# A change to a kernel

A Trainium2 kernel in raw Bass. Each change is traced through the code before it is run; then its result is given, and at the end why.

## The inputs

From the reference program:

~~~python
kernel_name = 'mk_dlrm_tower_d1_rec_r8_313ef2'
~~~

The reference program's inputs, by name, type and shape:

~~~text
r_dense_features: float32 [512, 128]
ids: int32 [512, 26]
tbl_0: float32 [1000, 128]
tbl_1: float32 [125000, 128]
tbl_2: float32 [1000, 128]
tbl_3: float32 [1250, 128]
tbl_4: float32 [1000, 128]
tbl_5: float32 [1250, 128]
tbl_6: float32 [1000, 128]
tbl_7: float32 [12500, 128]
tbl_8: float32 [12500, 128]
tbl_9: float32 [1250, 128]
tbl_10: float32 [1000, 128]
tbl_11: float32 [12500, 128]
tbl_12: float32 [1000, 128]
tbl_13: float32 [12500, 128]
tbl_14: float32 [1250, 128]
tbl_15: float32 [1000, 128]
tbl_16: float32 [1000, 128]
tbl_17: float32 [1000, 128]
tbl_18: float32 [1000, 128]
tbl_19: float32 [1000, 128]
tbl_20: float32 [12500, 128]
tbl_21: float32 [1000, 128]
tbl_22: float32 [12500, 128]
tbl_23: float32 [1000, 128]
tbl_24: float32 [1250, 128]
tbl_25: float32 [1250, 128]
W_top1: float32 [607, 512]
b_top1: float32 [512]
W_top2: float32 [512, 256]
b_top2: float32 [256]
W_top3: float32 [256, 1]
~~~

## The kernel

This version passes the check below. Lines that stand in the diff are not repeated here, as marked.

~~~python
import concourse.bass as bass
from concourse import mybir
from contextlib import ExitStack
P = 128
BATCH, D = 512, 128
TABLES = 26
TILES = BATCH // P
FEATURES = TABLES + 1
SLOTS = 32
H1, H2 = 512, 256
ONEHOT_TABLES = (0, 2, 4, 6, 10, 12)
GATHERED_TABLES = tuple(f for f in range(TABLES) if f not in ONEHOT_TABLES)
SLOT_TABLE = ONEHOT_TABLES + GATHERED_TABLES
N_ONEHOT, N_GATHERED = len(ONEHOT_TABLES), len(GATHERED_TABLES)
TABLE_ROWS = 1024
ROW_BLOCKS = TABLE_ROWS // P
TURN = 4
TURNS = -(-N_GATHERED // TURN)
# ... lines 19 to 46 stand in the diff
    return "scalar"
def drains(step):
    upto = RING[: RING.index(step) + 1]
    return sum(drained_by(s) == drained_by(step) for s in upto)
def dlrm_tower(nc, dense, ids, ids_rows, tables, onehot_tables, w1_dense, w1_pairs, w2, w3, b1, b2,
               identity, row_numbers, row_pick, out):
    f32, f32r, f16, i32 = (mybir.dt.float32, mybir.dt.float32r, mybir.dt.float16, mybir.dt.int32)
    ALU = mybir.AluOpType
    ACT = mybir.ActivationFunctionType
    ctx = ExitStack()
    with ctx:
        def sb(name, shape, dt):
            return ctx.enter_context(nc.sbuf_tensor(name, shape, dt))
        def psum(name, shape):
            return ctx.enter_context(nc.psum_tensor(name, shape, f32))
        def sem(name):
            return ctx.enter_context(nc.semaphore(name))
        ids_sb = sb("ids_sb", [P, TILES, TABLES], i32)
        ids_int = sb("ids_int", [N_ONEHOT, BATCH], i32)
        ids_half = sb("ids_half", [N_ONEHOT, BATCH], f16)
# ... lines 67 to 103 stand in the diff
        cleared = sem("cleared")
        ids_half_ready = sem("ids_half_ready")
        hi_ready = sem("hi_ready")
        lo_ready = sem("lo_ready")
        onehot_ready = sem("onehot_ready")
        wd_ready = sem("wd_ready")
# ... lines 110 to 121 stand in the diff
        y_filled = sem("y_filled")
        y_ready = sem("y_ready")
        block = ctx.enter_context(nc.Block())
        def tile(t):
            return slice(t * P, (t + 1) * P)
        def turned(q):
# ... lines 128 to 182 stand in the diff
        def _(pe):
            def take_bank(step):
                n = RING.index(step)
                if n >= 2:
                    pe.wait_ge(drained[drained_by(RING[n - 2])], drains(RING[n - 2]))
                return ring[n % 2]
            for step in STEPS:
                kind = step[0]
                if kind == "dense":
                    bank = take_bank(step)
                    pe.wait_ge(dense_landed, 32)
                    for t in range(TILES):
                        last = nc.tensor.transpose(bank[:, tile(t)], dense_sb[:, t, :], ident[:])
                    last.then_inc(ring_filled, 1)
                elif kind == "ids":
                    i = step[1]
                    bank = take_bank(step)
                    if i == 0:
                        pe.wait_ge(ids_half_ready, 1)
                    nc.tensor.matmul(bank[:], pick[:, i, :], ids_half[:], start=True, stop=True).then_inc(ring_filled, 1)
# ... lines 203 to 212 stand in the diff
                elif kind == "turn":
                    _, t, q = step
                    bank = take_bank(step)
                    if q == 0 and t == 0:
# ... lines 217 to 267 stand in the diff
                        pe.wait_ge(y_ready, t)
                    for m in range(H2 // P):
                        for k in range(H1 // P):
                            last = nc.tensor.matmul(h2_ps[:, tile(m)], w2_sb[:, k, tile(m)], h1[:, k, :],
                                                    start=(k == 0), stop=(k == H1 // P - 1))
                    last.then_inc(h2_filled, 1)
                else:
                    t = step[1]
                    pe.wait_ge(h2_scalar, t + 1)
                    pe.wait_ge(h2_vector, t + 1)
                    for k in range(H2 // P):
                        last = nc.tensor.matmul(y_ps, w3_sb[:, k:k + 1], h2[:, k, :],
                                                start=(k == 0), stop=(k == H2 // P - 1))
# ... lines 281 to 331 stand in the diff
                    if t >= 1:
                        act.wait_ge(y_filled, t)
# ... lines 334 to 340 stand in the diff
                                         y_ps.rearrange("p (s g) -> p s g", s=QUADS), ACT.Copy).then_inc(y_ready, 1)
# ... lines 342 to 394 stand in the diff
                    if t >= 1:
                        dve.wait_ge(y_filled, t)
                    for m in range(H2 // P):
                        last = nc.vector.tensor_scalar(h2[HIGH, m, :], h2_ps[HIGH, tile(m)], b2_sb[HIGH, m:m + 1], 0.0,
                                                       ALU.add, ALU.max)
                    last.then_inc(h2_vector, 1)
def layouts(inputs):
    import numpy as np
    def array(name):
        return np.ascontiguousarray(inputs[name])
    w1 = array("W_top1")
    w1_pairs = np.zeros((QUADS, SLOTS, K_TILES, H1), w1.dtype)
    feature = [0] + [1 + f for f in SLOT_TABLE]
    first = {}
    row = D
    for f in range(FEATURES):
        for g in range(f + 1, FEATURES):
            first[f, g] = row
            row += 1
    for c in range(1, FEATURES):
        for r in range(c):
            a, b = sorted((feature[r], feature[c]))
            w1_pairs[(c - 1) % QUADS, r, (c - 1) // QUADS] = w1[first[a, b]]
    onehot_tables = np.zeros((N_ONEHOT, TABLE_ROWS, D), w1.dtype)
    for i, f in enumerate(ONEHOT_TABLES):
        table = array(f"tbl_{f}")
        onehot_tables[i, :len(table)] = table
    ids = array("ids")
    out = {
# ... lines 424 to 432 stand in the diff
        "b2": np.ascontiguousarray(array("b_top2").reshape(H2 // P, P).T),
        "identity": np.eye(P, dtype=np.float32),
        "row_numbers": np.arange(TABLE_ROWS, dtype=np.float32).reshape(P, ROW_BLOCKS),
        "row_pick": np.repeat(np.eye(N_ONEHOT, dtype=np.float16)[:, :, None], P, axis=2),
    }
    for f in GATHERED_TABLES:
        out[f"tbl_{f}"] = array(f"tbl_{f}")
    return out
def kernel(**inputs):
    import numpy as np
    import concourse.bacc as bacc
    from concourse.bass_utils import run_bass_kernel_spmd
    nc = bacc.Bacc("TRN2", target_bir_lowering=False, num_devices=1)
    arrays, aps = {}, {}
    for name, a in layouts(inputs).items():
        arrays[f"in_{name}"] = a
        aps[name] = nc.dram_tensor(f"in_{name}", a.shape, mybir.dt.from_np(a.dtype), kind="ExternalInput").ap()
    out = nc.dram_tensor("out", (1, BATCH), mybir.dt.float32, kind="ExternalOutput").ap()
    tables = {f: aps.pop(f"tbl_{f}") for f in GATHERED_TABLES}
    dlrm_tower(nc, tables=tables, out=out, **aps)
    result = run_bass_kernel_spmd(nc, [arrays], core_ids=[0])
    return result.results[0]["out"].reshape(BATCH, 1)
~~~

## The check

Each version is built for the chip and then run in the instruction-level simulator with its race detector on. The run must end, and the outputs must be finite and agree with the reference within bounds. A version can fail by a data race, a semaphore race, a deadlock, NaN or inf, wrong values, a read of memory that it has not written, or a refusal by the build. The simulator fills memory that was never written with NaN and refuses most reads of bytes that still belong to an earlier tile. The race detector takes semaphore waits and drains, with what follows from them, as order. Queue order serves between TensorE's matmuls and transposes, except in the row-tile case below; on another engine it does not order a compute instruction's write after an earlier compute instruction's read, whatever the distance. It also counts as data races, when nothing orders them, two engines on one PSUM bank and 32-partition quadrant, reads included; two matmuls from different row tiles of one tiling mode into one bank and quadrant; and two Pool instructions in which different Q7 cores both read or both write the same 16 partitions, the cores being counted from each operand's start partition. A wait on an engine's compute instruction covers its earlier compute instructions. Most reads of SBUF or PSUM bytes last written under another tensor's name are refused, padding included.

## Change 1, to the kernel above

~~~diff
--- before.py
+++ after.py
@@ -19,28 +19,36 @@
 COLUMNS = FEATURES - 1
 LOW, HIGH = slice(0, 64), slice(64, 128)
 QUADS = 4
-GROUPS = P // QUADS // 2
+CHUNKS = 4
+GROUPS = P // QUADS // CHUNKS
 K_TILES = -(-COLUMNS // QUADS)
+PAIR_ROWS = COLUMNS
+GRAM_ROWS = (QUADS - 1) * SLOTS + PAIR_ROWS
 SPLIT_RING = 2
+WIDE = ROW_BLOCKS * D
+W_STAGES = -(-K_TILES * H1 // WIDE)
+STAGES = N_ONEHOT + W_STAGES + 1
 def columns_of(j):
     return len(range(j, COLUMNS, QUADS))
 def schedule():
-    steps = [("dense",), ("ids", 0)]
+    steps = [("ids", 0), ("dense",)]
     for i in range(N_ONEHOT):
         if i + 1 < N_ONEHOT:
             steps.append(("ids", i + 1))
         steps.append(("onehot", i))
+    steps += [("split_w", n) for n in range(W_STAGES + 1)]
     steps += [("turn", 0, q) for q in range(TURNS)]
     for t in range(TILES):
         ahead = [("turn", t + 1, q) for q in range(TURNS)] if t + 1 < TILES else []
-        for own in (("gram", t, 0), ("gram", t, 1), ("layer1", t), ("layer2", t), ("layer3", t)):
-            steps.append(own)
+        steps += [("gram", t, c) for c in range(CHUNKS)]
+        for own in (("layer1", t), ("turn_h1", t), ("layer2", t), ("layer3", t)):
             if ahead:
                 steps.append(ahead.pop(0))
+            steps.append(own)
         steps += ahead
     return steps
 STEPS = schedule()
-RING = [s for s in STEPS if s[0] in ("dense", "ids", "onehot", "turn")]
+RING = [s for s in STEPS if s[0] in ("dense", "ids", "onehot", "turn", "turn_h1")]
 def drained_by(step):
     if step[0] == "turn" and step[2] % 2 == 1:
         return "vector"
@@ -67,37 +75,40 @@
         pick = sb("pick", [N_ONEHOT, N_ONEHOT, P], f16)
         ident = sb("ident", [P, P], f32)
         row_no = sb("row_no", [P, ROW_BLOCKS], f32)
-        dense_sb = sb("dense_sb", [P, TILES, D], f32)
-        rows = sb("rows", [P, TILES, N_GATHERED, D], f32)
-        table_sb = sb("table_sb", [P, SPLIT_RING, ROW_BLOCKS, D], f32)
+        rows = sb("rows", [P, 2, N_GATHERED, D], f32)
+        staged = sb("staged", [P, SPLIT_RING, WIDE], f32)
         table_hi = sb("table_hi", [P, SPLIT_RING, ROW_BLOCKS, D], f32r)
         table_lo = sb("table_lo", [P, SPLIT_RING, ROW_BLOCKS, D], f32r)
         ids_bc = sb("ids_bc", [P, 2, BATCH], f16)
         onehot = sb("onehot", [P, 2, ROW_BLOCKS, BATCH], f32r)
         eT = sb("eT", [P, BATCH, SLOTS], f32)
         denseT = sb("denseT", [P, TILES, QUADS, P // QUADS], f32)
-        pairs = sb("pairs", [P, 2, K_TILES, QUADS, P // QUADS], f32)
-        wd2 = sb("wd2", [P, 2, H1], f32)
+        pairs = sb("pairs", [P, K_TILES, QUADS, P // QUADS], f32)
+        denseT_hi = sb("denseT_hi", [P, TILES, P], f32r)
+        denseT_lo = sb("denseT_lo", [P, TILES, P], f32r)
+        pairs_hi = sb("pairs_hi", [P, K_TILES, QUADS, P // QUADS], f32r)
+        pairs_lo = sb("pairs_lo", [P, K_TILES, QUADS, P // QUADS], f32r)
         wd = sb("wd", [P, H1], f32)
-        wp = sb("wp", [P, K_TILES, H1], f32)
+        w1_hi = sb("w1_hi", [P, K_TILES + 1, H1], f32r)
+        w1_lo = sb("w1_lo", [P, K_TILES + 1, H1], f32r)
         w2_sb = sb("w2_sb", [P, H1 // P, H2], f32)
         w3_sb = sb("w3_sb", [P, H2 // P], f32)
         b1_sb = sb("b1_sb", [P, H1 // P], f32)
         b2_sb = sb("b2_sb", [P, H2 // P], f32)
+        h1_rows = sb("h1_rows", [P, H1], f32)
+        dense_sb = h1_rows[:].rearrange("p (t d) -> p t d", t=TILES)
         h1 = sb("h1", [P, H1 // P, P], f32)
         h2 = sb("h2", [P, H2 // P, P], f32)
-        y = sb("y", [1, BATCH], f32)
+        y = ids_int[0:1, :].bitcast(f32)
         ring = [psum(f"ring{n}", [P, 512]) for n in range(2)]
-        gram = psum("gram", [P, GROUPS, P])
-        h1_ps = psum("h1_ps", [P, H1 // P, P])
+        gram = psum("gram", [P, 2, GROUPS, P])
+        h1_ps = psum("h1_ps", [P, H1])
         h2_ps = psum("h2_ps", [P, 512])
         y_ps = h2_ps[0:1, H2:H2 + P]
         ids_landed = sem("ids_landed")
         id_rows_landed = sem("id_rows_landed")
         dense_landed = sem("dense_landed")
-        table_landed = [sem(f"table_landed{n}") for n in range(SPLIT_RING)]
-        wd_landed = sem("wd_landed")
-        w1_landed = sem("w1_landed")
+        stage_landed = [sem(f"stage_landed{n}") for n in range(SPLIT_RING)]
         mlp_landed = sem("mlp_landed")
         rows_landed = [[sem(f"rows_landed{t}_{q}") for q in range(TURNS)] for t in range(TILES)]
         out_written = sem("out_written")
@@ -110,12 +121,14 @@
         ring_filled = sem("ring_filled")
         drained = {"scalar": sem("drained_scalar"), "vector": sem("drained_vector")}
         dense_copied = sem("dense_copied")
+        dense_lo_ready = sem("dense_lo_ready")
         gram_filled = sem("gram_filled")
         pairs_scalar = sem("pairs_scalar")
         pairs_vector = sem("pairs_vector")
+        pairs_hi_ready = sem("pairs_hi_ready")
+        pairs_lo_ready = sem("pairs_lo_ready")
         h1_filled = sem("h1_filled")
-        h1_scalar = sem("h1_scalar")
-        h1_vector = sem("h1_vector")
+        h1_copied = sem("h1_copied")
         h2_filled = sem("h2_filled")
         h2_scalar = sem("h2_scalar")
         h2_vector = sem("h2_vector")
@@ -128,55 +141,74 @@
             return range(q * TURN, min((q + 1) * TURN, N_GATHERED))
         def drain_target(step):
             if step[0] == "dense":
-                return eT[:, :, 0], BATCH
+                return eT[:, :, 0]
             if step[0] == "onehot":
-                return eT[:, :, 1 + step[1]], BATCH
+                return eT[:, :, 1 + step[1]]
             _, t, q = step
             slot = 1 + N_ONEHOT + q * TURN
             n = len(turned(q))
-            return eT[:, tile(t), slot:slot + n].rearrange("p b f -> p f b"), n * P
+            return eT[:, tile(t), slot:slot + n].rearrange("p b f -> p f b")
         def drain_source(step):
             bank = ring[RING.index(step) % 2]
             if step[0] == "turn":
                 n = len(turned(step[2]))
                 return bank[:, 0:n * P].rearrange("p (f b) -> p f b", f=n)
             return bank[:, 0:BATCH]
-        def pairs_parts(t, half, s, j):
+        def groups(c):
+            return slice(c * GROUPS, (c + 1) * GROUPS)
+        def pairs_parts(c, s, j):
             n = columns_of(j)
-            at = slice(half * GROUPS, (half + 1) * GROUPS)
             first = s * COLUMNS + j
-            src = gram[32 * s:32 * s + 32, :, first:first + QUADS * (n - 1) + 1:QUADS]
-            return (pairs[32 * j:32 * j + 32, t % 2, 0:n, s, at], src.rearrange("p g k -> p k g"))
+            src = gram[SLOTS * s:SLOTS * s + PAIR_ROWS, c % 2, :, first:first + QUADS * (n - 1) + 1:QUADS]
+            return pairs[SLOTS * j:SLOTS * j + PAIR_ROWS, 0:n, s, groups(c)], src.rearrange("p g k -> p k g")
+        def chunk_of(part, c):
+            return part[:, :, :, groups(c)]
+        def stage_parts(n):
+            slot = n % SPLIT_RING
+            if n < N_ONEHOT:
+                return (staged[:, slot].rearrange("p (k d) -> p k d", d=D), table_hi[:, slot], table_lo[:, slot])
+            if n == STAGES - 1:
+                return wd[:], w1_hi[:, K_TILES], w1_lo[:, K_TILES]
+            k = slice((n - N_ONEHOT) * (WIDE // H1), min((n - N_ONEHOT + 1) * (WIDE // H1), K_TILES))
+            size = k.stop - k.start
+            return (staged[:, slot, 0:size * H1].rearrange("p (k m) -> p k m", m=H1), w1_hi[:, k], w1_lo[:, k])
+        def stage_source(n):
+            if n < N_ONEHOT:
+                return onehot_tables[n]
+            if n == STAGES - 1:
+                return w1_dense
+            at = (n - N_ONEHOT) * WIDE
+            return w1_pairs[:, at:min(at + WIDE, K_TILES * H1)]
         @block.sync
         def _(sp):
             sp.dma_start(ids_sb[:], ids.rearrange("(t p) f -> p t f", p=P)).then_inc(ids_landed, 16)
             sp.dma_start(ids_int[:], ids_rows).then_inc(id_rows_landed, 16)
             sp.dma_start(pick[:], row_pick).then_inc(id_rows_landed, 16)
             sp.dma_start(row_no[:], row_numbers).then_inc(id_rows_landed, 16)
-            for i in range(min(SPLIT_RING, N_ONEHOT)):
-                sp.dma_start(table_sb[:, i], onehot_tables[i]).then_inc(table_landed[i], 16)
-                if i == 0:
-                    sp.dma_start(dense_sb[:], dense.rearrange("(t p) d -> p t d", p=P)).then_inc(dense_landed, 16)
+            for n in range(STAGES):
+                if n >= SPLIT_RING:
+                    sp.wait_ge(lo_ready, n - SPLIT_RING + 1)
+                source = stage_source(n)
+                sp.dma_start(staged[:, n % SPLIT_RING, 0:source.shape[1]], source).then_inc(stage_landed[n % SPLIT_RING], 16)
+                if n == 0:
+                    sp.dma_start(dense_sb, dense.rearrange("(t p) d -> p t d", p=P)).then_inc(dense_landed, 16)
                     sp.dma_start(ident[:], identity).then_inc(dense_landed, 16)
-            sp.dma_start(wd2[:], w1_dense).then_inc(wd_landed, 16)
-            for i in range(SPLIT_RING, N_ONEHOT):
-                sp.wait_ge(lo_ready, i - SPLIT_RING + 1)
-                sp.dma_start(table_sb[:, i % SPLIT_RING], onehot_tables[i]).then_inc(table_landed[i % SPLIT_RING], 16)
-            sp.dma_start(wp[:], w1_pairs).then_inc(w1_landed, 16)
             sp.dma_start(w2_sb[:], w2).then_inc(mlp_landed, 16)
             sp.dma_start(w3_sb[:], w3).then_inc(mlp_landed, 16)
             sp.dma_start(b1_sb[:], b1).then_inc(mlp_landed, 16)
             sp.dma_start(b2_sb[:], b2).then_inc(mlp_landed, 16)
             sp.wait_ge(y_ready, TILES)
-            sp.dma_start(out, y[:]).then_inc(out_written, 16)
+            sp.dma_start(out, y).then_inc(out_written, 16)
             sp.wait_ge(out_written, 16)
         @block.gpsimd
         def _(pool):
             pool.wait_ge(ids_landed, 16)
             for t in range(TILES):
                 for g, f in enumerate(GATHERED_TABLES):
+                    if t >= 2 and g % TURN == 0:
+                        pool.wait_ge(ring_filled, RING.index(("turn", t - 2, g // TURN)) + 1)
                     nc.gpsimd.indirect_dma_start(
-                        rows[:, t, g, :], None, tables[f],
+                        rows[:, t % 2, g, :], None, tables[f],
                         bass.IndirectOffsetOnAxis(ap=ids_sb[:, t, f:f + 1], axis=0),
                     ).then_inc(rows_landed[t][g // TURN], 16)
         @block.tensor
@@ -203,10 +235,11 @@
                 elif kind == "onehot":
                     i = step[1]
                     bank = take_bank(step)
-                    pe.wait_ge(lo_ready, i + 1)
-                    for k in range(ROW_BLOCKS):
-                        pe.wait_ge(onehot_ready, i * ROW_BLOCKS + k + 1)
-                        for n, part in enumerate((table_hi, table_lo)):
+                    for n, (part, ready) in enumerate(((table_hi, hi_ready), (table_lo, lo_ready))):
+                        pe.wait_ge(ready, i + 1)
+                        for k in range(ROW_BLOCKS):
+                            if n == 0:
+                                pe.wait_ge(onehot_ready, i * ROW_BLOCKS + k + 1)
                             last = nc.tensor.matmul(bank[:], part[:, i % SPLIT_RING, k, :], onehot[:, i % 2, k, :],
                                                     start=(k == 0 and n == 0), stop=(k == ROW_BLOCKS - 1 and n == 1))
                     last.then_inc(ring_filled, 1)
@@ -217,51 +250,55 @@
                         pe.wait_ge(dense_landed, 32)
                     pe.wait_ge(rows_landed[t][q], 16 * len(turned(q)))
                     for n, g in enumerate(turned(q)):
-                        last = nc.tensor.transpose(bank[:, n * P:(n + 1) * P], rows[:, t, g, :], ident[:])
+                        last = nc.tensor.transpose(bank[:, n * P:(n + 1) * P], rows[:, t % 2, g, :], ident[:])
                     last.then_inc(ring_filled, 1)
                 elif kind == "gram":
-                    _, t, half = step
-                    if half == 0:
+                    _, t, c = step
+                    if c == 0:
                         pe.wait_ge(cleared, 2)
                         for who in ("scalar", "vector"):
-                            mine = [s for s in RING if drained_by(s) == who and not (s[0] == "turn" and s[1] > t)]
-                            pe.wait_ge(drained[who], drains(mine[-1]))
-                    chunk = 2 * t + half
-                    if chunk >= 1:
-                        pe.wait_ge(pairs_scalar, chunk)
-                        pe.wait_ge(pairs_vector, chunk)
+                            slots = [s for s in RING if s[0] in ("dense", "onehot") or s[:2] == ("turn", t)]
+                            pe.wait_ge(drained[who], max(drains(s) for s in slots if drained_by(s) == who))
+                    chunk = CHUNKS * t + c
+                    if chunk >= 2:
+                        pe.wait_ge(pairs_scalar, chunk - 1)
+                        pe.wait_ge(pairs_vector, chunk - 1)
                     for g in range(GROUPS):
-                        b = t * P + (half * GROUPS + g) * QUADS
+                        b = t * P + (c * GROUPS + g) * QUADS
                         last = nc.tensor.matmul(
-                            gram[:, g, 0:QUADS * COLUMNS],
-                            eT[:, b:b + QUADS, :].rearrange("p b f -> p (b f)"),
+                            gram[0:GRAM_ROWS, c % 2, g, 0:QUADS * COLUMNS],
+                            eT[:, b:b + QUADS, :].rearrange("p b f -> p (b f)")[:, 0:GRAM_ROWS],
                             eT[:, b:b + QUADS, 1:FEATURES], start=True, stop=True)
                     last.then_inc(gram_filled, 1)
                 elif kind == "layer1":
                     t = step[1]
                     if t == 0:
-                        pe.wait_ge(w1_landed, 16)
-                        pe.wait_ge(wd_ready, 1)
-                        pe.wait_ge(dense_copied, 1)
-                    pe.wait_ge(pairs_scalar, 2 * t + 2)
-                    pe.wait_ge(pairs_vector, 2 * t + 2)
-                    if t >= 1:
-                        pe.wait_ge(h1_scalar, t)
-                        pe.wait_ge(h1_vector, t)
+                        pe.wait_ge(lo_ready, STAGES)
+                        pe.wait_ge(dense_lo_ready, 1)
+                    else:
+                        pe.wait_ge(h1_copied, t)
+                    pe.wait_ge(pairs_lo_ready, CHUNKS * (t + 1))
+                    k_tiles = [(denseT_hi[:, t], denseT_lo[:, t])]
+                    k_tiles += [(pairs_hi[:, k].rearrange("p s g -> p (s g)"), pairs_lo[:, k].rearrange("p s g -> p (s g)"))
+                                for k in range(K_TILES)]
+                    for n, (high, low) in enumerate(k_tiles):
+                        k = (n - 1) % (K_TILES + 1)
+                        nc.tensor.matmul(h1_ps[:], high, w1_hi[:, k], start=(n == 0), stop=False)
+                        nc.tensor.matmul(h1_ps[:], high, w1_lo[:, k], start=False, stop=False)
+                        last = nc.tensor.matmul(h1_ps[:], low, w1_hi[:, k], start=False, stop=(n == K_TILES))
+                    last.then_inc(h1_filled, 1)
+                elif kind == "turn_h1":
+                    t = step[1]
+                    bank = take_bank(step)
+                    pe.wait_ge(h1_copied, t + 1)
                     for m in range(H1 // P):
-                        nc.tensor.matmul(h1_ps[:, m, :], wd[:, tile(m)], denseT[:, t].rearrange("p s g -> p (s g)"),
-                                         start=True, stop=False)
-                        for k in range(K_TILES):
-                            last = nc.tensor.matmul(h1_ps[:, m, :], wp[:, k, tile(m)],
-                                                    pairs[:, t % 2, k].rearrange("p s g -> p (s g)"),
-                                                    start=False, stop=(k == K_TILES - 1))
-                    last.then_inc(h1_filled, 1)
+                        last = nc.tensor.transpose(bank[:, tile(m)], h1_rows[:, tile(m)], ident[:])
+                    last.then_inc(ring_filled, 1)
                 elif kind == "layer2":
                     t = step[1]
                     if t == 0:
                         pe.wait_ge(mlp_landed, 64)
-                    pe.wait_ge(h1_scalar, t + 1)
-                    pe.wait_ge(h1_vector, t + 1)
+                    pe.wait_ge(drained["scalar"], drains(("turn_h1", t)))
                     if t >= 1:
                         pe.wait_ge(h2_scalar, t)
                         pe.wait_ge(h2_vector, t)
@@ -281,51 +318,67 @@
                     last.then_inc(y_filled, 1)
         @block.scalar
         def _(act):
-            def split_high(i):
-                act.wait_ge(table_landed[i % SPLIT_RING], 16 * (i // SPLIT_RING + 1))
-                if i >= SPLIT_RING:
-                    act.wait_ge(ring_filled, RING.index(("onehot", i - SPLIT_RING)) + 1)
-                nc.scalar.activation(table_hi[:, i % SPLIT_RING], table_sb[:, i % SPLIT_RING], ACT.Copy).then_inc(hi_ready, 1)
+            def split_high(n):
+                if n == STAGES - 1:
+                    act.wait_ge(wd_ready, 1)
+                else:
+                    act.wait_ge(stage_landed[n % SPLIT_RING], 16 * (n // SPLIT_RING + 1))
+                if SPLIT_RING <= n < N_ONEHOT:
+                    act.wait_ge(ring_filled, RING.index(("onehot", n - SPLIT_RING)) + 1)
+                whole, high, _ = stage_parts(n)
+                nc.scalar.activation(high, whole, ACT.Copy).then_inc(hi_ready, 1)
             for step in STEPS:
                 kind = step[0]
-                if kind in ("dense", "ids", "onehot", "turn"):
-                    if drained_by(step) != "scalar":
-                        continue
-                    if kind == "ids":
-                        split_high(step[1])
+                if kind == "ids":
+                    i = step[1]
                     act.wait_ge(ring_filled, RING.index(step) + 1)
-                    if kind == "ids":
-                        i = step[1]
-                        if i >= 2:
-                            act.wait_ge(onehot_ready, (i - 1) * ROW_BLOCKS)
-                        nc.scalar.activation(ids_bc[:, i % 2, :], drain_source(step), ACT.Copy).then_inc(drained["scalar"], 1)
-                    elif kind == "dense":
-                        nc.scalar.activation(
-                            denseT[:], drain_source(step).rearrange("p (t g s) -> p t s g", t=TILES, s=QUADS),
-                            ACT.Copy).then_inc(dense_copied, 1)
-                    if kind != "ids":
-                        to, _ = drain_target(step)
-                        nc.scalar.activation(to, drain_source(step), ACT.Copy).then_inc(drained["scalar"], 1)
+                    if i >= 2:
+                        act.wait_ge(onehot_ready, (i - 1) * ROW_BLOCKS)
+                    nc.scalar.activation(ids_bc[:, i % 2, :], drain_source(step), ACT.Copy).then_inc(drained["scalar"], 1)
+                    split_high(i)
+                elif kind == "split_w":
+                    split_high(N_ONEHOT + step[1])
+                elif kind == "dense":
+                    act.wait_ge(ring_filled, RING.index(step) + 1)
+                    nc.scalar.activation(
+                        denseT[:], drain_source(step).rearrange("p (t g s) -> p t s g", t=TILES, s=QUADS),
+                        ACT.Copy).then_inc(dense_copied, 1)
+                    nc.scalar.activation(drain_target(step), drain_source(step), ACT.Copy).then_inc(drained["scalar"], 1)
+                    act.wait_ge(dense_copied, 1)
+                    nc.scalar.activation(denseT_hi[:], denseT[:].rearrange("p t s g -> p t (s g)"),
+                                         ACT.Copy).then_inc(dense_copied, 1)
+                elif kind in ("onehot", "turn") and drained_by(step) == "scalar":
+                    act.wait_ge(ring_filled, RING.index(step) + 1)
+                    nc.scalar.activation(drain_target(step), drain_source(step), ACT.Copy).then_inc(drained["scalar"], 1)
                 elif kind == "gram":
-                    _, t, half = step
-                    act.wait_ge(gram_filled, 2 * t + half + 1)
-                    if half == 0 and t >= 2:
-                        act.wait_ge(h1_filled, t - 1)
+                    _, t, c = step
+                    chunk = CHUNKS * t + c
+                    act.wait_ge(gram_filled, chunk + 1)
+                    if t >= 1 and c == 0:
+                        act.wait_ge(pairs_lo_ready, CHUNKS * t)
+                    if chunk == 0:
+                        act.wait_ge(cleared, 2)
                     for s in (0, 1):
                         for j in range(QUADS):
-                            to, of = pairs_parts(t, half, s, j)
+                            to, of = pairs_parts(c, s, j)
                             last = nc.scalar.activation(to, of, ACT.Copy)
                     last.then_inc(pairs_scalar, 1)
-                elif kind == "layer1":
+                    act.wait_ge(pairs_scalar, chunk + 1)
+                    act.wait_ge(pairs_vector, chunk + 1)
+                    if t >= 1 and c == 0:
+                        act.wait_ge(h1_filled, t)
+                    nc.scalar.activation(chunk_of(pairs_hi, c), chunk_of(pairs, c), ACT.Copy).then_inc(pairs_hi_ready, 1)
+                elif kind == "turn_h1":
                     t = step[1]
                     if t == 0:
                         act.wait_ge(mlp_landed, 64)
                     else:
                         act.wait_ge(h2_filled, t)
-                    act.wait_ge(h1_filled, t + 1)
+                    act.wait_ge(ring_filled, RING.index(step) + 1)
                     for m in range(H1 // P):
-                        last = nc.scalar.activation(h1[LOW, m, :], h1_ps[LOW, m, :], ACT.Relu, bias=b1_sb[LOW, m:m + 1])
-                    last.then_inc(h1_scalar, 1)
+                        last = nc.scalar.activation(h1[:, m, :], ring[RING.index(step) % 2][:, tile(m)], ACT.Relu,
+                                                    bias=b1_sb[:, m:m + 1])
+                    last.then_inc(drained["scalar"], 1)
                 elif kind == "layer2":
                     t = step[1]
                     act.wait_ge(h2_filled, t + 1)
@@ -334,7 +387,7 @@
                     for m in range(H2 // P):
                         last = nc.scalar.activation(h2[LOW, m, :], h2_ps[LOW, tile(m)], ACT.Relu, bias=b2_sb[LOW, m:m + 1])
                     last.then_inc(h2_scalar, 1)
-                else:
+                elif kind == "layer3":
                     t = step[1]
                     act.wait_ge(y_filled, t + 1)
                     nc.scalar.activation(y[:, tile(t)].rearrange("p (g s) -> p s g", s=QUADS),
@@ -342,53 +395,63 @@
         @block.vector
         def _(dve):
             nc.vector.memset(eT[:, :, FEATURES:SLOTS], 0.0).then_inc(cleared, 1)
-            nc.vector.memset(pairs[64:128, :, K_TILES - 1], 0.0).then_inc(cleared, 1)
+            nc.vector.memset(pairs[:], 0.0).then_inc(cleared, 1)
             dve.wait_ge(id_rows_landed, 48)
             nc.vector.tensor_copy(ids_half[:], ids_int[:]).then_inc(ids_half_ready, 1)
+            def split_low(n):
+                if n == STAGES - 1:
+                    dve.wait_ge(stage_landed[n % SPLIT_RING], 16 * (n // SPLIT_RING + 1))
+                    nc.vector.tensor_tensor(wd[:], staged[:, n % SPLIT_RING, 0:H1], staged[:, n % SPLIT_RING, H1:2 * H1],
+                                            ALU.add).then_inc(wd_ready, 1)
+                dve.wait_ge(hi_ready, n + 1)
+                if SPLIT_RING <= n < N_ONEHOT:
+                    dve.wait_ge(ring_filled, RING.index(("onehot", n - SPLIT_RING)) + 1)
+                whole, high, low = stage_parts(n)
+                nc.vector.tensor_tensor(low, whole, high.bitcast(f32), ALU.subtract).then_inc(lo_ready, 1)
             for step in STEPS:
                 kind = step[0]
                 if kind == "ids":
                     i = step[1]
-                    slot = i % SPLIT_RING
-                    dve.wait_ge(hi_ready, i + 1)
-                    if i >= SPLIT_RING:
-                        dve.wait_ge(ring_filled, RING.index(("onehot", i - SPLIT_RING)) + 1)
-                    nc.vector.tensor_tensor(table_lo[:, slot], table_sb[:, slot], table_hi[:, slot].bitcast(f32),
-                                            ALU.subtract).then_inc(lo_ready, 1)
                     dve.wait_ge(drained["scalar"], drains(step))
                     if i >= 2:
                         dve.wait_ge(ring_filled, RING.index(("onehot", i - 2)) + 1)
                     for k in range(ROW_BLOCKS):
                         nc.vector.tensor_scalar(onehot[:, i % 2, k, :], ids_bc[:, i % 2, :], row_no[:, k:k + 1], None,
                                                 ALU.is_equal).then_inc(onehot_ready, 1)
+                    split_low(i)
+                elif kind == "split_w":
+                    split_low(N_ONEHOT + step[1])
+                    if step[1] == 0:
+                        dve.wait_ge(dense_copied, 2)
+                        nc.vector.tensor_tensor(denseT_lo[:], denseT[:].rearrange("p t s g -> p t (s g)"),
+                                                denseT_hi[:].bitcast(f32), ALU.subtract).then_inc(dense_lo_ready, 1)
                 elif kind == "turn" and drained_by(step) == "vector":
                     dve.wait_ge(ring_filled, RING.index(step) + 1)
-                    to, _ = drain_target(step)
-                    nc.vector.tensor_copy(to, drain_source(step)).then_inc(drained["vector"], 1)
+                    nc.vector.tensor_copy(drain_target(step), drain_source(step)).then_inc(drained["vector"], 1)
                 elif kind == "gram":
-                    _, t, half = step
-                    if t == 0 and half == 0:
-                        dve.wait_ge(wd_landed, 16)
-                        nc.vector.tensor_tensor(wd[:], wd2[:, 0], wd2[:, 1], ALU.add).then_inc(wd_ready, 1)
-                    dve.wait_ge(gram_filled, 2 * t + half + 1)
-                    if half == 0 and t >= 2:
-                        dve.wait_ge(h1_filled, t - 1)
+                    _, t, c = step
+                    chunk = CHUNKS * t + c
+                    dve.wait_ge(gram_filled, chunk + 1)
+                    if t >= 1 and c == 0:
+                        dve.wait_ge(pairs_lo_ready, CHUNKS * t)
+                    if chunk == 0:
+                        dve.wait_ge(cleared, 2)
                     for s in (2, 3):
                         for j in range(QUADS):
-                            to, of = pairs_parts(t, half, s, j)
+                            to, of = pairs_parts(c, s, j)
                             last = nc.vector.tensor_copy(to, of)
                     last.then_inc(pairs_vector, 1)
+                    dve.wait_ge(pairs_hi_ready, chunk + 1)
+                    if t >= 1 and c == 0:
+                        dve.wait_ge(h1_filled, t)
+                    nc.vector.tensor_tensor(chunk_of(pairs_lo, c), chunk_of(pairs, c), chunk_of(pairs_hi, c).bitcast(f32),
+                                            ALU.subtract).then_inc(pairs_lo_ready, 1)
                 elif kind == "layer1":
                     t = step[1]
-                    if t == 0:
-                        dve.wait_ge(mlp_landed, 64)
-                    else:
-                        dve.wait_ge(h2_filled, t)
                     dve.wait_ge(h1_filled, t + 1)
-                    for m in range(H1 // P):
-                        last = nc.vector.tensor_scalar(h1[HIGH, m, :], h1_ps[HIGH, m, :], b1_sb[HIGH, m:m + 1], 0.0,
-                                                       ALU.add, ALU.max)
-                    last.then_inc(h1_vector, 1)
+                    if t >= 1:
+                        dve.wait_ge(ring_filled, RING.index(("turn_h1", t - 1)) + 1)
+                    nc.vector.tensor_copy(h1_rows[:], h1_ps[:]).then_inc(h1_copied, 1)
                 elif kind == "layer2":
                     t = step[1]
                     dve.wait_ge(h2_filled, t + 1)
@@ -424,9 +487,9 @@
         "dense": array("r_dense_features"),
         "ids": ids,
         "ids_rows": np.ascontiguousarray(ids.T[list(ONEHOT_TABLES)]),
-        "onehot_tables": onehot_tables.reshape(N_ONEHOT, P, ROW_BLOCKS, D),
-        "w1_dense": np.ascontiguousarray(np.stack([w1[:D], w1[row:row + D]], axis=1)),
-        "w1_pairs": w1_pairs.reshape(P, K_TILES, H1),
+        "onehot_tables": onehot_tables.reshape(N_ONEHOT, P, WIDE),
+        "w1_dense": np.concatenate([w1[:D], w1[row:row + D]], axis=1),
+        "w1_pairs": w1_pairs.reshape(P, K_TILES * H1),
         "w2": np.ascontiguousarray(array("W_top2").reshape(H1 // P, P, H2).transpose(1, 0, 2)),
         "w3": np.ascontiguousarray(array("W_top3").reshape(H2 // P, P).T),
         "b1": np.ascontiguousarray(array("b_top1").reshape(H1 // P, P).T),
~~~

### Trace

1. The hunks, in order.
   - Constants: CHUNKS=4, GROUPS=8, PAIR_ROWS=26, GRAM_ROWS=122, WIDE=1024, W_STAGES=4, STAGES=11. The schedule gains `split_w` and `turn_h1`, and RING gains `turn_h1`.
   - Buffers: `rows` goes to two slots, `staged` replaces three load buffers, hi/lo f32r copies appear, `pairs` loses its second slot, `dense_sb` views `h1_rows`, and `y` views `ids_int`. `gram` is split in two and `h1_ps` becomes [P, 512].
   - Semaphores: `stage_landed`, `dense_lo_ready`, `pairs_hi_ready`, `pairs_lo_ready`, `h1_copied`.
   - Helpers, then SP staging loop, Pool ring wait, PE onehot/turn/gram/layer1/turn_h1/layer2, ACT, DVE, and host layouts.

2. SBUF bytes per partition.
   - `ids_sb` 416, `ids_int` 2048, `ids_half` 1024, `pick` 1536, `ident` 512 and `row_no` 32 give 5568.
   - `rows` 20480 gives 26048. `staged`, `table_hi` and `table_lo` at 8192 each give 50624. `ids_bc` 2048 and `onehot` 32768 give 85440. `eT` 65536 gives 150976.
   - `denseT` 2048, `pairs` 3584, dense hi/lo 4096, pairs hi/lo 7168 and `wd` 2048 give 169920. `w1_hi` and `w1_lo` at 16384 each give 202688.
   - `w2_sb` 4096, the small three 32, `h1_rows` 2048, `h1` 2048 and `h2` 1024 give 211936.
   - The limit is about 212992. The same sum for the passing version is 212448, so the new total is smaller, with 64 bytes of possible padding in both. It fits.

3. PSUM: ring takes 2 banks, `gram` 2*8*128*4 = 8 KiB = 4 banks, `h1_ps` 1, `h2_ps` 1. That is 8. Each `c % 2` half is exactly two banks.

4. Ring order: ids0=0, dense=1, ids1=2, onehot0=3, ids2=4, ..., onehot4=11, onehot5=12, turns of tile 0 = 13..17. Then turn(1,0)=18, turn(1,1)=19, turn_h1(0)=20, turn(1,2)=21, turn(1,3)=22, turn(1,4)=23, and finally turn_h1(3)=36. `take_bank` at 20 waits for the drain of 18, and at 36 for RING[34], turn(3,3), on the vector count. Every ring step increments its drain count once: dense by its eT copy (after the denseT copy on ACT), turn_h1 by its last activation. The counts hold.

5. Staging. Stage n≥2 waits `lo_ready` ≥ n-1, meaning stage n-2 was read by DVE; `split_low` waits `hi_ready`, so ACT's read is covered too. Stage 2 waits 1, stage 6 waits 5, stage 10 waits 9. Landed values are 16*(n//2+1), up to 96 for n=10, from stages 0,2,4,6,8,10. Only one DMA per slot semaphore is in flight. Stage 9 is columns 3072:3584, k=6:7, size 1, and `source.shape[1]`=512. Shapes agree.

6. Does stage 10 cycle? ACT waits `wd_ready`; DVE makes `wd` before waiting `hi_ready` 11, after `hi_ready` 10 served stage 9. No cycle, and DVE's read of its own `wd` follows its completion through ACT.

7. One-hot part. ACT's `split_high(2)` waits onehot0's fill, for which PE had waited `lo_ready` 1, so DVE's old read of `table_hi` is also behind it. PE runs eight hi products after `hi_ready` and each `onehot_ready`, then eight lo after `lo_ready`; start only at k=0,n=0. DVE builds onehot i before `split_low(i)`, and PE does not need lo earlier. ACT's ids i write to `ids_bc` waits `(i-1)*8`, the reads of i-2. Start-up runs: SP issues stage 0, dense, ident, stage 1 without waits. PE ids0 needs only `ids_half_ready`.

8. `rows` with two slots: for t=2, g=0 Pool waits fill 14 (turn(0,0) at 13), and for t=3, g=16 it waits fill 24 (turn(1,4) at 23). Those transposes read the slot being replaced, and they come before any PE wait on the new rows. Closed by `pool.wait_ge(ring_filled, ...)`.

9. Gram coverage. The output is rows 0:122; readers take 32s..32s+26, the last 96:122. All read rows are written. Weight rows r run 0..25, since r<c≤26, so 26 rows suffice. Rows 26..31 of each `pairs` block, and k=6 for j=2,3, are zero from `memset(pairs[:])`; ACT and DVE wait `cleared` 2 at chunk 0. No NaN enters the hi split. eT slots 27..31 are cleared before PE reads.

10. Gram banks. Chunk 2 waits both counts ≥1, releasing chunk 0; chunk 15 waits 14, releasing chunk 13. ACT reads quadrants 0 and 1, DVE 2 and 3; PE writes the other bank pair. No bank and quadrant is shared at once.

11. Single `pairs` buffer. At t=1, c=0 both engines wait `pairs_lo_ready` 4. That count follows DVE's reads and, through `pairs_hi_ready`, ACT's reads. ACT's hi split waits its own count and DVE's (chunk+1), so all four s are present; DVE's lo split waits hi. Both wait `h1_filled` ≥ t before overwriting hi/lo that PE read. PE's layer1(t-1) is earlier in its stream and needs only counts 4t, so no deadlock arises.

12. Layer1: n=0 uses k=7 (dense), n=1..7 use k=0..6. One `start` over the 512-column bank, then 23 accumulating products, stop on the last; omitting only lo*lo keeps precision. Waits: `lo_ready` 11, `dense_lo_ready`, `pairs_lo_ready`; later tiles wait `h1_copied` t. Operands are all f32r. Sample order is (s, g) in both dense and pairs, matching the final `p (g s)` view of y. The output has samples as rows, and `turn_h1` turns each 128-column block back for bias per partition.

13. Is `h1_rows` safe against the dense rows? DVE's first write follows `h1_filled` 1, after PE's dense transposes; later writes follow turn_h1(t-1)'s fill. The view keeps the tensor's name. `y` on `ids_int` is written by ACT only after `y_filled`, which descends from `ids_half_ready`, so DVE's read is finished.

14. Removed waits. DVE lost `mlp_landed`, yet it still reads `b2_sb`. It waits `h2_filled` 1, and PE waited `mlp_landed` 64 before layer2(0). ACT's b1 read has its own wait. `h1` rewriting waits `h2_filled` t; layer2 reads after the scalar drain of turn_h1(t). `dense_copied` has 1 then 2, both from ACT; ACT waits 1 before reading `denseT`, DVE waits 2.

15. Operand legality: `chunk_of` has free dims 7, 4, 8, within the three-dimensional patterns that the Trainium skill (DVE scalar operands and state) gives for tensor_tensor; all its inputs start at partition 0. Partition starts of pairs copies are 0/32/64/96 with 26 partitions. The host's `w1_dense` [128,1024] and `w1_pairs` [128,3584] match the slices.

16. Weighing: no fault was found. The riskiest new access is the overwrite of the single `pairs` and its hi/lo copies across tiles, closed by `wait_ge(pairs_lo_ready, CHUNKS * t)` and `wait_ge(h1_filled, t)`. Remaining doubt lies in the narrow SBUF margin and builder rules on the new views. The forecast is a pass.

Verdict before the run: it passes the check (chance of passing: 88 in 100).

### Result

The version deadlocked.

~~~text
DeadlockException: Deadlock detected!
simulate(): machine quiescent with 10 timeline(s) still parked — deadlock:
  Core 0: PE waits for ACT, ACT waits for PE.
  Core 0: PE is stuck at I-520 (EventSemaphore, just before kernel.py:316): h2_scalar (Sem146) is 0 and must be >= 1. ACT I-1147 (Activation, kernel.py:388) would add 1, but comes 52 instructions after I-1081, where ACT is stuck; 3 more instructions would add to it.
  Core 0: ACT is stuck at I-1081 (Activation, kernel.py:352): ring_filled (Sem133) is 13 and must be >= 14. PE I-545 (Matmult, kernel.py:253) would add 1, but comes 19 instructions after I-520, where PE is stuck; 23 more instructions would add to it.
  Core 0: PL is stuck at I-210 (RegisterMove, just before kernel.py:210): ring_filled (Sem133) is 13 and must be >= 14. PE I-545 (Matmult, kernel.py:253) would add 1, but comes 19 instructions after I-520, where PE is stuck; 23 more instructions would add to it.
  Core 0: SP is stuck at I-83 (DMACopy, kernel.py:201): y_ready (Sem149) is 0 and must be >= 4. ACT I-1149 (Activation, kernel.py:393) would add 1, but comes 53 instructions after I-1081, where ACT is stuck; 3 more instructions would add to it.
~~~

## Trying a fix

PE waits at I-520 for `h2_scalar` 1 while `ring_filled` is 13. Thirteen fills cover ring indices 0 to 12, through the last onehot, so turn(0,0) is not yet filled. ACT and Pool wait for its 14. Change 1 puts five `split_w` steps before those turns. PE has no branch for them, so its closing `else:`, meant for layer3, takes ("split_w", 0): t = 0, and it waits for `h2_scalar` 1. ACT adds that only in layer2, behind its own wait for 14. SP's `y_ready` wait follows from this. PE must pass over `split_w`. Naming layer3 in its last branch does so and leaves each wait and count intact. ACT's last branch already names layer3, and DVE's chain has no catch-all.

~~~diff
--- before.py
+++ after.py
@@ -309,5 +309,5 @@
                                                     start=(k == 0), stop=(k == H1 // P - 1))
                     last.then_inc(h2_filled, 1)
-                else:
+                elif kind == "layer3":
                     t = step[1]
                     pe.wait_ge(h2_scalar, t + 1)
~~~

With the branch named, PE goes from the last onehot straight to turn(0,0) and makes fill 14, which frees ACT and Pool. `y_filled` rises once per tile instead of five times more. No buffer, wait or count is added. The gram, `layer1` and `turn_h1` parts have not yet run, so a race or wrong values there may have been hidden; their waits, recounted, close. A pass is likely. Chance of passing: 88 in 100.

The patched version passed the check.

The pass confirms that naming layer3 in PE's last branch ends the deadlock, and that gram, `layer1` and `turn_h1`, which the first run never reached, hold in the simulator; the patched version was not run on a chip. The patch cures the fault: it adds no wait and takes back no part of the change. The printed ACT and DVE chains need no second mend.

## Why change 1 failed

A wait whose increment depends on the waiter's own later work never ends; the rule comes from the code and the message. Before the change, `schedule()` made no kind but layer3 that reached PE's `else:`. The semaphore waits are real instructions, and the Trainium skill (Debugging Trainium Hangs) names unsatisfiable waits as a cause of hangs.

The trace in hindsight. No step ran `split_w` through the PE dispatch. Step 1 recorded that the schedule gains it, but listed PE's work as onehot, turn, gram, layer1, turn_h1 and layer2. Step 4 walked RING, which omits `split_w`, so the PE stream from `STEPS` was never walked. An engine without work for a kind was in effect taken to skip it.

The diff turns ACT's `else:` into `elif kind == "layer3":` and leaves PE's alone, which was the printed hint.

Step 8 is true in what it says: those transposes do come before any PE wait on the new rows. It did not ask whether PE reaches turn(0, 0) at all. Step 4's "The counts hold" is true of the numbers but not of reaching them. Step 11's "no deadlock arises" holds only for the layer1 wait it examined. Step 16's "no fault was found" rests on these gaps, and its forecast of a pass was false.

To carry over. When a change adds a step kind to a schedule that several engines walk, run each engine's full if/elif/else chain on that kind, and look first for a bare `else:` that used to mean one particular kind.
